# Two-layer transformer with circuit embedding, quaternion attention, gated and expert FFNs

A Trainium2 kernel in raw Bass, and a series of changes to it. Each change is traced through the code, then its result is given.

The kernel embeds 8 sequences of 256 tokens from a simulated circuit into `H`, 16 tiles of 128 rows by 192 columns, and adds to it two attention layers and two feed-forward layers. Each engine runs one hand-written stream, and counting semaphores order every exchange between them. In the first attention Tensor, Scalar, Vector and Sync walk the same `STEPS` at different lags; two PSUM banks rotate among the small "misc" products, counted by `misc_full` and `misc_free0` or `misc_free1`. Vector turns the moments in `mv` into `rstd` and `nmr` before each normalization. In the feed-forward layers Sync loads weights, GpSimd prepares their splits, Tensor multiplies groups of four tiles, Scalar applies Gelu or Silu, and Vector adds the results into `H`.

## The inputs

The reference program's inputs, by name, type and shape:

~~~text
x: int32 [8, 256]
L0_tok_quantum_params: float32 [8000, 3, 6, 2]
L0_tok_post_w: float32 [192, 6]
L0_tok_post_b: float32 [192]
L0_attn_wqkv_r: float32 [48, 144]
L0_attn_wqkv_i: float32 [48, 144]
L0_attn_wqkv_j: float32 [48, 144]
L0_attn_wqkv_k: float32 [48, 144]
L0_attn_wp_r: float32 [48, 48]
L0_attn_wp_i: float32 [48, 48]
L0_attn_wp_j: float32 [48, 48]
L0_attn_wp_k: float32 [48, 48]
L0_attn_bp: float32 [192]
L0_ffn_fc1_w: float32 [768, 192]
L0_ffn_fc1_b: float32 [768]
L0_ffn_fc2_w: float32 [192, 768]
L0_ffn_fc2_b: float32 [192]
L0_ffn_gate_pair: float32 [6, 2, 192]
L0_ffn_atom_in_w: float32 [5, 768, 192]
L0_ffn_atom_in_b: float32 [5, 768]
L0_ffn_atom_out_w: float32 [5, 192, 768]
L0_ffn_atom_out_b: float32 [5, 192]
L0_ffn_balance_bias: float32 [6, 2]
L1_ffn_router_w: float32 [192, 8]
L1_ffn_w_gate: float32 [8, 192, 192]
L1_ffn_w_up: float32 [8, 192, 192]
L1_ffn_w_down: float32 [8, 192, 192]
L1_ffn_ws_gate: float32 [192, 768]
L1_ffn_ws_up: float32 [192, 768]
L1_ffn_ws_down: float32 [768, 192]
L1_ffn_sg_w: float32 [192, 1]
L1_ffn_sg_b: float32 [1]
~~~

## The kernel

This version passes the check below. Parts that the changes do not touch are left out, as marked.

~~~python
import math
from contextlib import ExitStack
import numpy as np
import concourse.bass as bass
from concourse import mybir
from concourse.alu_op_type import AluOpType as ALU
F32 = mybir.dt.float32
F32R = mybir.dt.float32r
I32 = mybir.dt.int32
ACT = mybir.ActivationFunctionType
AX = mybir.AxisListType
P = 128
B, SEQ, D = 8, 256, 192
TPB = SEQ // P
NT = B * TPB
DA, DB = P, D - P
NQ, NL = 6, 3
NANG = NL * 2 * NQ
VOCAB = 8000
EPS = 1e-5
TWO_PI = 2.0 * math.pi
PI_SAFE = 3.1415925
ROUND = 1.5 * 2.0 ** 23
TWO_PI_HI = 6.28125
TWO_PI_LO = TWO_PI - TWO_PI_HI
EVW = 32
NBANK = 512
def angle(layer, rz, q0=0, n=NQ):
    at = (2 * layer + rz) * NQ + q0
    return slice(at, at + n)
class Chain:
    def __init__(self, eng, sem):
        self.eng, self.sem, self.n = eng, sem, 0
    def __call__(self, ins):
        self.n += 1
        ins.then_inc(self.sem, 1)
        self.eng.wait_ge(self.sem, self.n)
    def go(self, ins):
        self.n += 1
        ins.then_inc(self.sem, 1)
        return self.n
    def after(self, n):
        self.eng.wait_ge(self.sem, n)
def moments(eng, link, buf, tiles):
    for t in tiles:
        n = link.go(eng.bn_stats(buf["st"][:, t, :], buf["H"][:, t, :]))
    for i, t in enumerate(tiles):
        link.after(n - len(tiles) + 1 + i)
        m = link.go(eng.bn_aggr(buf["mv"][:, t, :], buf["st"][:, t, :]))
    link.after(m)
def statistics_on_vector(eng, link, sem, buf, stage):
    mv, rstd, nmr = buf["mv"], buf["rstd"], buf["nmr"]
    eng.tensor_scalar(rstd[:, :], mv[:, :, 1], EPS, None, ALU.add).then_inc(sem["var_ready"], 1)
    eng.wait_ge(sem["std_ready"], stage + 1)
    link(eng.reciprocal(rstd[:, :], rstd[:, :]))
    link(eng.scalar_tensor_tensor(nmr[:, :], mv[:, :, 0], -1.0, rstd[:, :], ALU.mult, ALU.mult))
def root_on_scalar(eng, sem, buf, stage):
    eng.wait_ge(sem["var_ready"], stage + 1)
    eng.activation(buf["rstd"][:, :], buf["rstd"][:, :], ACT.Sqrt).then_inc(sem["std_ready"], 1)
def five(eng, out, w, xa, xb, cols, stationary_is_weight):
    pairs = [(w[0], xa[:, 0, cols]), (w[1], xa[:, 0, cols]), (w[0], xa[:, 1, cols]), (w[2], xb[:, cols]), (w[3], xb[:, cols])]
    for n, (ww, xx) in enumerate(pairs):
        a, b = (ww, xx) if stationary_is_weight else (xx, ww)
        ins = eng.matmul(out, a, b, start=n == 0, stop=n == 4)
    return ins
def circuit_on_vector(eng, link, sem, buf):
# ... lines 67 to 69 left out
    R, ZM, XP, W, U, M = buf["R"], buf["ZM"], buf["XP"], buf["W"], buf["U"], buf["M"]
    E, PP, TZ, G, OZ, OX, evp = buf["E"], buf["PP"], buf["TZ"], buf["G"], buf["OZ"], buf["OX"], buf["evp"]
    def mul(o, a, b):
        link(v.tensor_tensor(o, a, b, ALU.mult))
    def add(o, a, b):
        link(v.tensor_tensor(o, a, b, ALU.add))
    def neg(o, a):
        link(v.tensor_scalar(o, a, -1.0, None, ALU.mult))
    def wide(a, shape):
        return a.broadcast_to(shape)
# ... lines 80 to 128 left out
    def contract(q, n):
        mul(M[:, 0:2, 0:n, :], W[:, 1::-1, 0:n, :], wide(rX[:, q, :].unsqueeze(1).unsqueeze(1), [P, 2, n, T16]))
        add(U[:, 3:0:-2, 0:n, :], W[:, 0:2, 0:n, :], M[:, 0:2, 0:n, :])
        mul(M[:, 0:2, 0:n, :], W[:, 2:4, 0:n, :], wide(R[:, 1:3, q, :].unsqueeze(2), [P, 2, n, T16]))
        mul(M[:, 2:4, 0:n, :], W[:, 2:4, 0:n, :], wide(R[:, 2:4, q, :].unsqueeze(2), [P, 2, n, T16]))
        add(U[:, 0:3:2, 0:n, :], M[:, 0:4:2, 0:n, :], M[:, 1:4:2, 0:n, :])
# ... lines 135 to 145 left out
    E_I, E_Z, E_X, E_Y = (E[:, i, :, :] for i in range(4))
    X4, Y4, I4, Z4, P1, T1 = 0, 1, 2, 3, 10, 11
    def dot(o, pairs, g=0):
        for n, (a, b) in enumerate(pairs):
            mul(o if n == 0 else G[:, g, :], a, b)
            if n:
                add(o, o, G[:, g, :])
# ... lines 153 to 189 left out
    CZ = G[:, 36:40, :]
# ... lines 191 to 247 left out
NH, HD, NC = 8, 24, 4
QD = HD // NC
NU = NC + 1
HG = 4
SROW = 3 * 32 + HD
BIAS_ROWS = 2
VBLK = 32
QSIGN = [[1, -1, -1, -1], [1, 1, -1, 1], [1, 1, 1, -1], [1, -1, 1, 1]]
VSIGN = [[1, 1, 1, 1], [1, -1, 1, -1], [1, -1, -1, 1], [1, 1, -1, -1]]
LSIGN = [[1, 1, 1, 1], [-1, 1, -1, 1], [-1, 1, 1, -1], [-1, -1, 1, 1]]
NQKV = 2 * NU * P + D
NMAX, NEXP = 3, 2
BANK_MAX, BANK_EXP, BANK_AV, BANK_MISC = 0, NMAX, NMAX + NEXP, 6
VSLOT = 4
LEAD_X, LEAD_U, LEAD_V = -12, -11, -6
LAG_MAX, LAG_EXP, LAG_AV = 8, 10, 11
LAG_PAIR, LAG_OT, LAG_PROJ = 13, 20, 22
STEPS = range(LEAD_X, NH * (B - 1) + LAG_PROJ + 1)
def head_at(s, lag):
    n = s - lag
    return (n // NH, n % NH) if 0 <= n < NH * B else None
# ... lines 269 to 288 left out
def misc_uses():
    return {item: n for n, item in enumerate(item for s in STEPS for item in misc_items(s))}
def wait_misc_done(eng, sem, n):
    eng.wait_ge(sem[f"misc_free{n % 2}"], n // 2 + 1)
def attention_on_tensor(nc, eng, sem, buf, ps):
# ... lines 294 to 296 left out
    def do_misc(item):
# ... lines 298 to 336 left out
        elif kind == "proj":
            eng.wait_ge(sem["ot_half"], b + 1)
            wait_misc_done(eng, sem, use[("ot", b)])
            for t in range(TPB):
                out = misc[:, D * t:D * t + D]
                eng.matmul(out, buf["ot"][:, P * t:P * t + P], buf["wp"][:, 0, :], start=True, stop=False)
                ins = eng.matmul(out, buf["ot"][0:DB, SEQ + P * t:SEQ + P * t + P], buf["wp"][0:DB, 1, :],
                                 start=False, stop=True)
        ins.then_inc(sem["misc_full"], 1)
    def scores_for_max(b, h, k):
        t, cp = k // 2, k % 2
        n = 4 * (NH * b + h) + k
        if n >= NMAX:
            eng.wait_ge(sem["mx_done"], n - NMAX + 1)
        for c in (2 * cp, 2 * cp + 1):
            ins = eng.matmul(ps[:, BANK_MAX + n % NMAX, SEQ * (c % 2):SEQ * (c % 2) + SEQ],
                             QK[0:SROW, b % 2, c, h, P * t:P * t + P], QK[0:SROW, b % 2, NC, h, :],
                             start=True, stop=True)
        ins.then_inc(sem["p1_full"], 1)
    def scores_for_exp(b, h, k):
        t, cp = k // 2, k % 2
        n = 4 * (NH * b + h) + k
        if n >= NEXP:
            eng.wait_ge(sem["exp_done"], n - NEXP + 1)
        eng.matmul(ps[:, BANK_EXP + n % NEXP, :], QK[0:SROW + BIAS_ROWS, b % 2, NC, h, P * t:P * t + P],
                   QK[0:SROW + BIAS_ROWS, b % 2, 2 * cp:2 * cp + 2, h, :], start=True, stop=True).then_inc(sem["p2_full"], 1)
    def values(b, h):
        n = NH * b + h
# ... lines 365 to 374 left out
        ins.then_inc(sem["av_full"], 1)
    eng.wait_ge(sem["wqkv_ready"], 1)
    eng.wait_ge(sem["wp_ready"], 1)
    eng.wait_ge(sem["vs_clear"], 1)
# ... lines 379 to 402 left out
def attention_on_scalar(nc, eng, sem, buf, ps):
    use = misc_uses()
    VS, PT, OTs, HL = buf["VS"], buf["PT"], buf["OTs"], buf["HL"]
    def do_misc(item):
        n, kind, b = use[item], item[0], item[1]
        misc = ps[:, BANK_MISC + n % 2, :]
        if kind in ("x", "u", "v", "ot"):
            eng.wait_ge(sem["misc_full"], n + 1)
        if kind == "x":
            if b:
                eng.wait_ge(sem["misc_full"], use[("v", b - 1)] + 1)
            eng.activation(buf["xa"][:, 0, :], misc[:, 0:SEQ], ACT.Copy).then_inc(sem["hi_ready"], 1)
            eng.activation(buf["xb"][0:DB, :], misc[0:DB, SEQ:2 * SEQ], ACT.Copy).then_inc(sem["hi_ready"], 1)
        elif kind == "u":
            u = item[2]
            if b >= 2 and u == 0:
                for j in range(HG):
                    eng.wait_ge(sem[f"qk_in{b % 2}{j}"], 96 * (b // 2))
            eng.activation(HL[:, b % 2, 0, u, :, :].rearrange("p g n -> p (g n)"), misc, ACT.Copy).then_inc(sem["hi_ready"], 1)
        elif kind == "v":
            if b >= VSLOT:
                eng.wait_ge(sem["av_full"], NH * (b - VSLOT + 1))
            for t in range(TPB):
                src = misc[:, D * t:D * t + D].rearrange("p (h a e) -> p h a e", h=NH, e=QD)
                eng.activation(VS[:, b % VSLOT, t, :, :, 0:QD], src, ACT.Copy)\
                   .then_inc(sem["vs_half"] if t == 0 else sem[f"misc_free{n % 2}"], 1)
        elif kind == "ot":
            eng.activation(buf["ot"][:, 0:SEQ], misc[:, 0:SEQ], ACT.Copy).then_inc(sem["ot_half"], 1)
            eng.activation(buf["ot"][0:DB, SEQ:2 * SEQ], misc[0:DB, SEQ:2 * SEQ], ACT.Copy).then_inc(sem[f"misc_free{n % 2}"], 1)
    def exponentials(b, h, k):
        t, cp = k // 2, k % 2
        m = NH * b + h
        n = 4 * m + k
        eng.wait_ge(sem["p2_full"], n + 1)
        if m >= 2 and k == 0:
            eng.wait_ge(sem["av_full"], m - 1)
        eng.activation(PT[:, m % 2, t, 2 * cp:2 * cp + 2, :].rearrange("p c n -> p (c n)"), ps[:, BANK_EXP + n % NEXP, :],
                       ACT.Exp, scale=float(HD) ** -0.5).then_inc(sem["exp_done"], 1)
    def copy_out(b, h):
        n = NH * b + h
        eng.wait_ge(sem["av_full"], n + 1)
        if n >= 4:
            m = n - 4
            eng.wait_ge(sem["misc_full"], use[("pair", m // NH, m % NH // 2)] + 1)
        eng.activation(OTs[:, h % 4, :], ps[:, BANK_AV, 0:SEQ], ACT.Copy).then_inc(sem["av_out"], 1)
    for s in STEPS:
        x, v = head_at(s, LAG_EXP), head_at(s, LAG_AV)
# ... lines 450 to 463 left out
def attention_on_vector(nc, eng, link, sem, buf, ps):
    use = misc_uses()
    H, HL = buf["H"], buf["HL"]
    hi_seen = [0]
    def hi(n=1):
        hi_seen[0] += n
        eng.wait_ge(sem["hi_ready"], hi_seen[0])
    def normalize(b):
        if b >= 2:
            eng.wait_ge(sem["misc_full"], use[("x", b - 2)] + 1)
        for t in range(TPB):
            k = TPB * b + t
# ... lines 476 to 481 left out
    def do_misc(item):
# ... lines 483 to 494 left out
        elif kind == "pair":
            k = item[2]
            eng.wait_ge(sem["misc_full"], n + 1)
            G = misc.rearrange("p (g e) -> p g e", e=8)
            link(eng.reciprocal(buf["rec"][:, :], G[:, 0:64:NC, QD]))
            link(eng.tensor_tensor(buf["rs"][:, :, :, :], buf["rec"][:, :].rearrange("p (k c) -> p k c", c=NC).unsqueeze(3).broadcast_to([P, 4, NC, NC]),
                                   buf["vsign"][:, :, :].unsqueeze(1).broadcast_to([P, 4, NC, NC]), ALU.mult))
            TM = buf["TM"]
# ... lines 503 to 511 left out
            if b and k == 0:
                eng.wait_ge(sem["misc_full"], use[("ot", b - 1)] + 1)
            dst = buf["o"][:, :, 2 * HD * k:2 * HD * k + 2 * HD].rearrange("p t (h a e) -> p h t a e", h=2, a=NC)
            m = lambda a: a.rearrange("p (h t) a e -> p h t a e", h=2)
            eng.tensor_tensor(dst, m(T0), m(T3[:, :, ::-1, :]), ALU.add).then_inc(sem["o_ready"], 1)
            eng.wait_ge(sem["o_ready"], 4 * b + k + 1)
        elif kind == "max":
            eng.wait_ge(sem["misc_full"], n + 1)
            if b:
                eng.wait_ge(sem["nm_in"], 32 * b)
            M = NC * NH
            eng.tensor_scalar(buf["nm"][0:M, 0, :], misc[0:M, 0:SEQ], -1.0, None, ALU.mult).then_inc(sem["nm_ready"], 1)
            eng.wait_ge(sem["nm_ready"], b + 1)
            eng.scalar_tensor_tensor(buf["nm"][0:M, 1, :], misc[0:M, 0:SEQ], -1.0, buf["nm"][0:M, 0, :].bitcast(F32),
                                     ALU.mult, ALU.subtract).then_inc(free, 1)
        elif kind == "proj":
            eng.wait_ge(sem["misc_full"], n + 1)
            eng.wait_ge(sem["bp_added"], b + 1)
            dst = H[:, TPB * b:TPB * b + TPB, :]
            eng.tensor_tensor(dst, misc[:, 0:TPB * D].rearrange("p (t d) -> p t d", t=TPB), dst, ALU.add).then_inc(free, 1)
            wait_misc_done(eng, sem, n)
            moments(eng, link, buf, range(TPB * b, TPB * b + TPB))
    def maximum(b, h, k):
        t, cp = k // 2, k % 2
        n = 4 * (NH * b + h) + k
        if b >= 2 and h == 0 and k == 0:
            eng.wait_ge(sem["misc_full"], use[("max", b - 2)] + 1)
        eng.wait_ge(sem["p1_full"], n + 1)
        eng.reduce_max(buf["mx"][:, b % 2, t, :].rearrange("p (c h) -> p c h", h=NH)[:, 2 * cp:2 * cp + 2, h],
                       ps[:, BANK_MAX + n % NMAX, :].rearrange("p (c n) -> p c n", c=2), AX.X).then_inc(sem["mx_done"], 1)
    normalize(0)
    for s in STEPS:
        m = head_at(s, 0)
        items = misc_items(s)
        if m:
            for k in range(3):
                maximum(*m, k)
# ... lines 549 to 556 left out
def attention_on_sync(nc, eng, sem, buf):
# ... lines 558 to 560 left out
    for s in STEPS:
        if ("max", (s - LAG_MAX) // NH) in misc_items(s):
# ... lines 563 to 565 left out
            if b >= 2:
                eng.wait_ge(sem["p2_full"], 4 * NH * (b - 1))
            for k in range(2):
                eng.dma_start(QK[SROW + k:SROW + k + 1, b % 2, 0:NC, :, :].bitcast(F32),
# ... lines 570 to 572 left out
        if n % 2 == 0 and 0 <= b < B:
            wait_misc_done(eng, sem, use[("u", b, NU - 1)])
            wait_misc_done(eng, sem, use[("u", b, NU - 2)])
            if b >= 2:
                eng.wait_ge(sem["p2_full"], 4 * (NH * (b - 2) + 2 * j + 2))
            for blk, parts in ((0, [(0, 0, NU)]), (1, [(1, 0, NC), (0, NC, NU)]), (2, [(0, 0, NC), (1, NC, NU)]), (3, [(1, 0, NU)])):
                for half, u0, u1 in parts:
                    eng.dma_start(QK[32 * blk:32 * blk + HD, b % 2, u0:u1, 2 * j:2 * j + 2, :].rearrange("r u g n -> r u (g n)").bitcast(F32),
                                  HL[32 * j:32 * j + HD, b % 2, half, u0:u1, :, :].rearrange("r u g n -> r u (g n)").bitcast(F32)).then_inc(sem[f"qk_in{b % 2}{j}"], 16)
GT = 4
NG = NT // GT
GW = GT * P
SPLIT = (True, False, True)
HI_BASE = (0, 2 * NG, 3 * NG)
def transposed_on_vector(eng, link, sem, buf, ps, k):
    H, xn = buf["H"], buf[f"xn{k}"]
    for t in range(NT):
        eng.tensor_scalar(xn[:, t, :], H[:, t, :], buf["rstd"][:, t:t + 1], buf["nmr"][:, t:t + 1],
                          ALU.mult, ALU.add).then_inc(sem["xt_xn"], 1)
    if SPLIT[k]:
        xa, xb = buf[f"xa{k}"], buf[f"xb{k}"]
        for g in range(NG):
            cols, bank = slice(GW * g, GW * g + GW), 2 * (g % 2)
            eng.wait_ge(sem["xt_hi"], HI_BASE[k] + 2 * (g + 1))
            eng.tensor_tensor(xa[:, 1, cols], ps[:, bank, :], xa[:, 0, cols].bitcast(F32), ALU.subtract).then_inc(sem["xt_lo"], 1)
            eng.tensor_tensor(xb[DB:P, cols], ps[0:DB, bank + 1, :], xb[0:DB, cols].bitcast(F32), ALU.subtract).then_inc(sem["xt_free"], 1)
# ... lines 599 to 609 left out
def transposed_on_scalar(eng, sem, buf, ps, k):
    for g in range(NG):
        cols, bank = slice(GW * g, GW * g + GW), 2 * (g % 2)
        eng.wait_ge(sem["xt_full"], NG * k + g + 1)
        if SPLIT[k]:
            eng.activation(buf[f"xa{k}"][:, 0, cols], ps[:, bank, :], ACT.Copy).then_inc(sem["xt_hi"], 1)
            eng.activation(buf[f"xb{k}"][0:DB, cols], ps[0:DB, bank + 1, :], ACT.Copy).then_inc(sem["xt_hi"], 1)
        else:
            eng.activation(buf["xtA"][:, cols], ps[:, bank, :], ACT.Copy).then_inc(sem["xt_hi"], 1)
            eng.activation(buf["xtB"][:, cols], ps[0:DB, bank + 1, :], ACT.Copy).then_inc(sem["xt_free"], 1)
def x_ready(eng, sem, k, g):
    eng.wait_ge(sem["xt_free"], NG * k + g + 1)
    eng.wait_ge(sem["xt_hi"], HI_BASE[k] + (2 if SPLIT[k] else 1) * (g + 1))
    if SPLIT[k]:
        eng.wait_ge(sem["xt_lo"], NG * (k // 2) + g + 1)
def load_runs(eng, dst, src, sem):
    eng.dma_start(dst[:, 0, :], src[0:DA, :]).then_inc(sem, 16)
    for half in range(2):
        eng.dma_start(dst[DB * half:DB * half + DB, 1, :], src[DA:D, :]).then_inc(sem, 16)
HF = 768
MF = HF // P
NCLS, NA = 6, 5
NCT = B * NCLS
LEFT = 3
def classes_of(atom):
    return slice(2 * atom, 2 * atom + 2) if atom < LEFT else slice(atom - LEFT, NCLS, 2)
def ffn0_on_sync(eng, sem, buf, io):
    eng.wait_ge(sem["misc_full"], misc_uses()[("v", B - 1)] + 1)
    load_runs(eng, buf["w1f"], io["fc1"], sem["w1_in"])
    eng.dma_start(buf["w2"][:, :, :], io["fc2"].rearrange("(m p) d -> p m d", p=P)).then_inc(sem["w2_in"], 16)
    eng.wait_ge(sem["p2_full"], 4 * NH * (B - 1))
    eng.dma_start(buf["b1"][:, :], io["fc1_b"]).then_inc(sem["b1_in"], 16)
    eng.dma_start(buf["b2"][:, :], io["fc2_b"].partition_broadcast(P)).then_inc(sem["b2_in"], 16)
    eng.dma_start(buf["gp"][0:NCT, :, :], io["gate_pair"]).then_inc(sem["gate_in"], 16)
    eng.dma_start(buf["bal"][0:NCT, :], io["balance"]).then_inc(sem["gate_in"], 16)
    eng.dma_start(buf["aob"][0:NCT, :, :], io["atom_out_b"]).then_inc(sem["aob_in"], 16)
    eng.dma_start(buf["ain"][:, :, 0, :], io["atom_in"][:, 0:DA, :].rearrange("a p h -> p a h")).then_inc(sem["ain_in"], 16)
    eng.dma_start(buf["ain"][0:DB + 1, :, 1, :], io["atom_in"][:, DA:D + 1, :].rearrange("a p h -> p a h")).then_inc(sem["ain_in"], 16)
    eng.wait_ge(sem["p2_full"], 4 * NH * B)
    eng.dma_start(buf["aout"][:, :, :, :], io["atom_out"].rearrange("a (m p) d -> p a m d", p=P)).then_inc(sem["aout_in"], 16)
    wait_misc_done(eng, sem, len(misc_uses()) - 1)
    for b in range(B):
        eng.dma_start(buf["hc"][NCLS * b:NCLS * b + NCLS, :], buf["H"][0:NCLS, TPB * b, :]).then_inc(sem["hc_in"], 16)
    for b in range(B):
        eng.wait_ge(sem["xt_xn"], TPB * b + 1)
        eng.dma_start(buf["xc"][NCLS * b:NCLS * b + NCLS, :], buf["xn0"][0:NCLS, TPB * b, :]).then_inc(sem["xc_in"], 16)
    eng.wait_ge(sem["cls_done"], 1)
    for b in range(B):
        eng.wait_ge(sem["f0_add"], TPB * b + 1)
        eng.dma_start(buf["H"][0:NCLS, TPB * b, :], buf["hc"][NCLS * b:NCLS * b + NCLS, :]).then_inc(sem["h2_in"], 16)
def ffn0_on_gpsimd(eng, link, sem, buf):
    W, wf = buf["w1"], buf["w1f"]
    eng.wait_ge(sem["w1_in"], 48)
    link(eng.tensor_copy(W[:, 0:4:2, :], wf[:, :, :]))
    eng.tensor_tensor(W[:, 1:4:2, :], wf[:, :, :], W[:, 0:4:2, :].bitcast(F32), ALU.subtract).then_inc(sem["w1_ready"], 1)
    wait_misc_done(eng, sem, len(misc_uses()) - 1)
    eng.memset(buf["mh"][:, :, :, :], 0.0).then_inc(sem["mh_zero"], 1)
    eng.memset(buf["xct"][:, :, :], 1.0).then_inc(sem["xct_ones"], 1)
    eng.wait_ge(sem["b2_in"], 16)
    eng.wait_ge(sem["hc_in"], 16 * B)
    for t in range(0, NT, 2):
        eng.wait_ge(sem["xt_xn"], t + 2)
        tiles = buf["H"][:, t:t + 2, :]
        eng.tensor_tensor(tiles, tiles, buf["b2"][:, :].unsqueeze(1).broadcast_to([P, 2, D]), ALU.add).then_inc(sem["b2_added"], 1)
def ffn0_on_tensor(eng, sem, buf, ps):
    w1, w2, hid, mh, ident = buf["w1"], buf["w2"], buf["hid0"], buf["mh"], buf["ident"]
    xct = buf["xct"]
    transposed_on_tensor(eng, sem, buf, ps, 0)
    def hidden(g):
        x_ready(eng, sem, 0, g)
        for m in range(MF):
            n = MF * g + m
            if n >= 2:
                eng.wait_ge(sem["f0_act"], n - 1)
            five(eng, ps[:, 4 + n % 2, :], [w1[:, s, P * m:P * m + P] for s in range(4)], buf["xa0"], buf["xb0"],
                 slice(GW * g, GW * g + GW), True).then_inc(sem["f0_full"], 1)
    def down(g):
        eng.wait_ge(sem["f0_act"], MF * (g + 1))
        for t in range(GT):
            n = GT * g + t
            if n >= 2:
                eng.wait_ge(sem["f0_add"], n - 1)
            for m in range(MF):
                ins = eng.matmul(ps[:, 6 + n % 2, 0:D], hid[:, g % 2, m, P * t:P * t + P], w2[:, m, :],
                                 start=m == 0, stop=m == MF - 1)
            ins.then_inc(sem["f0_out"], 1)
    eng.wait_ge(sem["w1_ready"], 1)
    hidden(0)
    eng.wait_ge(sem["xc_in"], 16 * B)
    eng.wait_ge(sem["xt_free"], NG)
    eng.transpose(ps[:, 0, 0:NCT], buf["xc"][0:NCT, 0:DA], ident[0:NCT, 0:NCT])
    eng.transpose(ps[0:DB, 0, 64:64 + NCT], buf["xc"][0:NCT, DA:D], ident[0:NCT, 0:NCT]).then_inc(sem["xct_psum"], 1)
# ... lines 702 to 704 left out
    for a in range(NA):
        n = 2 if a < LEFT else 3
        if a >= 2:
            eng.wait_ge(sem["atom_act"], sum(2 if x < LEFT else 3 for x in range(a - 1)))
        xs = [xct[0:k, r, :].rearrange("k (b n) -> k b n", n=NCLS)[:, :, classes_of(a)] for r, k in ((0, P), (1, DB + 1))]
        for m in range(MF):
# ... lines 711 to 729 left out
def ffn0_on_scalar(eng, sem, buf, ps):
# ... lines 731 to 734 left out
    eng.activation(buf["ge"][0:NCT, :], buf["gl"][0:NCT, :], ACT.Exp).then_inc(sem["gate_exp"], 1)
    eng.wait_ge(sem["b1_in"], 16)
    def gelus(g):
        for m in range(MF):
            n = MF * g + m
            eng.wait_ge(sem["f0_full"], n + 1)
            if g >= 2:
                eng.wait_ge(sem["f0_out"], GT * (g - 1))
            eng.activation(buf["hid0"][:, g % 2, m, :], ps[:, 4 + n % 2, :], ACT.Gelu, bias=buf["b1"][:, m:m + 1]).then_inc(sem["f0_act"], 1)
    gelus(0)
    eng.wait_ge(sem["xct_psum"], 1)
    eng.wait_ge(sem["xct_ones"], 1)
    eng.activation(buf["xct"][:, 0, :], ps[:, 0, 0:NCT], ACT.Copy).then_inc(sem["xct_ready"], 1)
    eng.activation(buf["xct"][0:DB, 1, :], ps[0:DB, 0, 64:64 + NCT], ACT.Copy).then_inc(sem["xct_ready"], 1)
    gelus(1)
    eng.wait_ge(sem["mh_zero"], 1)
# ... lines 751 to 761 left out
def ffn0_on_vector(eng, link, sem, buf, ps):
    wait_misc_done(eng, sem, len(misc_uses()) - 1)
    statistics_on_vector(eng, link, sem, buf, 1)
    transposed_on_vector(eng, link, sem, buf, ps, 0)
    xc, gp, gq, gs, gl, ge, gr = (buf[n] for n in ("xc", "gp", "gq", "gs", "gl", "ge", "gr"))
    C = slice(0, NCT)
# ... lines 768 to 788 left out
    def adds(g):
        for t in range(GT):
            n = GT * g + t
            eng.wait_ge(sem["f0_out"], n + 1)
            eng.wait_ge(sem["b2_added"], n // 2 + 1)
            eng.tensor_tensor(buf["H"][:, n, :], ps[:, 6 + n % 2, 0:D], buf["H"][:, n, :], ALU.add).then_inc(sem["f0_add"], 1)
            if n % TPB:
                eng.wait_ge(sem["f0_add"], n + 1)
                moments(eng, link, buf, [n])
    adds(0)
# ... lines 799 to 808 left out
SCW = 3 * P
# ... lines 810 to 812 left out
    def scores(b):
        x_ready(eng, sem, 1, b // 2)
        if b >= 2:
            eng.wait_ge(sem["a1_masked"], b - 1)
        for t, (at, w) in enumerate(((0, P), (P, 2 * P))):
            rows, cols = slice(SEQ * b + P * t, SEQ * b + P * t + P), slice(SEQ * b, SEQ * b + w)
            out = ps[:, 4 + b % 2, at:at + w]
            eng.matmul(out, A[:, rows], A[:, cols], start=True, stop=False)
            ins = eng.matmul(out, Bm[:, rows], Bm[:, cols], start=False, stop=True)
        ins.then_inc(sem["a1_scores"], 1)
# ... lines 823 to 839 left out
def attn1_on_scalar(eng, sem, buf, ps):
    transposed_on_scalar(eng, sem, buf, ps, 1)
    for b in range(B):
# ... lines 843 to 849 left out
        if b >= 2:
            eng.wait_ge(sem["a1_av"], b - 1)
        eng.activation(buf["pt1"][:, b % 2, :], ps[:, 6, 0:SCW], ACT.Copy).then_inc(sem["a1_pt"], 1)
def attn1_on_vector(eng, link, sem, buf, ps):
    eng.wait_ge(sem["h2_in"], 16 * B)
# ... lines 855 to 858 left out
    def mask(b):
        eng.wait_ge(sem["a1_scores"], b + 1)
        if b >= 2:
            eng.wait_ge(sem["a1_exp"], 2 * (b - 1))
        eng.scalar_tensor_tensor(buf["sc1"][:, b % 2, :], ps[:, 4 + b % 2, 0:SCW], float(D) ** -0.5, buf["mask"][:, :],
                                 ALU.mult, ALU.add).then_inc(sem["a1_masked"], 1)
        eng.wait_ge(sem["a1_masked"], b + 1)
        link(eng.reduce_max(buf["m1"][:, b % 2, 0:1], buf["sc1"][:, b % 2, 0:P], AX.X))
        link(eng.reduce_max(buf["m1"][:, b % 2, 1:2], buf["sc1"][:, b % 2, P:SCW], AX.X))
        eng.tensor_scalar(buf["m1"][:, b % 2, :], buf["m1"][:, b % 2, :], -1.0, None, ALU.mult).then_inc(sem["a1_shift"], 1)
# ... lines 869 to 877 left out
        for t in range(TPB):
            h = buf["H"][:, TPB * b + t, :]
            eng.scalar_tensor_tensor(h, ps[:, 7, D * t:D * t + D], buf["rec1"][:, t:t + 1], h, ALU.mult, ALU.add).then_inc(sem["a1_add"], 1)
        eng.wait_ge(sem["a1_add"], TPB * (b + 1))
        moments(eng, link, buf, range(TPB * b, TPB * b + TPB))
NE, TOPK = 8, 2
HE, HS = D, HF
HALL = NE * HE + HS
MR, MA = NE * HE // P, HALL // P
RW = NE + 2
LOROW = 32
NGATE = NE + 1
WC = HF // 2
NWC = 2 * HALL // WC
def ffn1_on_sync(eng, sem, buf, io):
    eng.wait_ge(sem["f0_add"], NT)
    eng.wait_ge(sem["h2_in"], 16 * B)
    eng.dma_start(buf["wd"][:, :, :], io["w_down"].rearrange("(m p) d -> p m d", p=P)).then_inc(sem["wd_in"], 16)
    eng.dma_start(buf["sgb"][:, :], io["sg_b"].partition_broadcast(P)).then_inc(sem["sgb_in"], 16)
    load_runs(eng, buf["wrf"], io["router"], sem["wr_in"])
    for n in range(NWC):
        if n >= 2:
            eng.wait_ge(sem["wgu_ready"], n - 1)
        load_runs(eng, buf["wgf"][:, n % 2, :, :], io["w_gate_up"][:, WC * n:WC * n + WC], sem[f"wgu_in{n % 2}"])
def ffn1_on_gpsimd(eng, link, sem, buf, io):
    eng.wait_ge(sem["f0_add"], NT)
    eng.wait_ge(sem["h2_in"], 16 * B)
    eng.dma_start(buf["sel"][0:2 * LOROW, :, :], io["select"]).then_inc(sem["sel_in"], 16)
    eng.memset(buf["mask"][:, :], 0.0).then_inc(sem["mask_zero"], 1)
    eng.wait_ge(sem["mask_zero"], 1)
    for k in (0, 2):
        tile = buf["mask"][:, P * k:P * k + P]
        eng.affine_select(out=tile, in_=tile, compare_op=ALU.is_ge, fill=-1e9, base=0, pattern=[[-1, P]],
                          channel_multiplier=1).then_inc(sem["mask_ready"], 1)
    eng.memset(buf["gt"][:, :].bitcast(F32), 0.0).then_inc(sem["gt_zero"], 1)
    eng.wait_ge(sem["wr_in"], 48)
    link(eng.tensor_copy(buf["wr"][:, 0:4:2, :], buf["wrf"][:, :, :]))
    eng.tensor_tensor(buf["wr"][:, 1:4:2, :], buf["wrf"][:, :, :], buf["wr"][:, 0:4:2, :].bitcast(F32), ALU.subtract).then_inc(sem["wr_ready"], 1)
    for n in range(NWC):
        eng.wait_ge(sem[f"wgu_in{n % 2}"], 48 * (n // 2 + 1))
        cols, wf, W = slice(WC * n, WC * n + WC), buf["wgf"][:, n % 2, :, :], buf["wgu"]
        link(eng.tensor_copy(W[:, 0:4:2, cols], wf))
        eng.tensor_tensor(W[:, 1:4:2, cols], wf, W[:, 0:4:2, cols].bitcast(F32), ALU.subtract).then_inc(sem["wgu_ready"], 1)
    for g in range(NG):
        for m in range(MA):
            n = MA * g + m
            eng.wait_ge(sem["f1_prod"], n + 1)
            eng.wait_ge(sem["f1_gb"], gb_count(g, m))
            if g:
                eng.wait_ge(sem["f1_out"], GT * g)
            gb = buf["gb"][:, m % 2, :] if m < MR else buf["gbs"][:, :]
            eng.tensor_tensor(buf["hid1"][:, m, :], buf["prod"][:, n % 2, :], gb, ALU.mult).then_inc(sem["f1_hid"], 1)
def gb_count(g, m):
    return (MR + 1) * g + min(m, MR) + 1
def ffn1_on_tensor(eng, sem, buf, ps):
# ... lines 933 to 940 left out
    def gate_up(g, m):
        n = MA * g + m
        cols = slice(GW * g, GW * g + GW)
        if n >= 2:
            eng.wait_ge(sem["f1_silu"], n - 1)
        five(eng, ps[:, n % 2, :], [W[:, s, P * m:P * m + P] for s in range(4)], buf["xa2"], buf["xb2"], cols, True)\
            .then_inc(sem["f1_gate"], 1)
        if n >= 2:
            eng.wait_ge(sem["f1_prod"], n - 1)
        five(eng, ps[:, 2 + n % 2, :], [W[:, s, HALL + P * m:HALL + P * m + P] for s in range(4)], buf["xa2"], buf["xb2"], cols, True)\
            .then_inc(sem["f1_up"], 1)
    def spread(g, m):
        k = (MR + 1) * g + m
        if k >= 2:
            eng.wait_ge(sem["f1_gb"], k - 1)
        eng.matmul(ps[:, 4 + k % 2, :], buf["sel"][0:2 * LOROW, m, :], buf["gt"][0:2 * LOROW, GW * g:GW * g + GW],
                   start=True, stop=True).then_inc(sem["f1_spread"], 1)
    def down(g):
        for t in range(GT):
            n = GT * g + t
            if n >= 2:
                eng.wait_ge(sem["f1_add"], n - 1)
            eng.wait_ge(sem["f1_hid"], MA * (g + 1))
            for m in range(MA):
                ins = eng.matmul(ps[:, 6 + n % 2, 0:D], hid[:, m, P * t:P * t + P], wd[:, m, :], start=m == 0, stop=m == MA - 1)
            ins.then_inc(sem["f1_out"], 1)
    eng.wait_ge(sem["wd_in"], 16)
    for g in range(NG):
        for m in range(MA):
# ... lines 970 to 972 left out
            if g == 0 and m == 1:
                eng.wait_ge(sem["gates_ready"], 1)
                for t in range(NT):
# ... lines 976 to 978 left out
                    if t % GT == GT - 1:
                        ins.then_inc(sem["gt_psum"], 1)
                eng.wait_ge(sem["gt_done"], NG)
                eng.wait_ge(sem["sel_in"], 16)
                spread(g, 0)
                spread(g, 1)
            elif (g or m > 1) and m <= MR:
                spread(g, m)
        down(g)
def ffn1_on_scalar(eng, sem, buf, ps):
    transposed_on_scalar(eng, sem, buf, ps, 2)
    eng.wait_ge(sem["router_shift"], 1)
    eng.activation(buf["rl"][:, :, :], buf["rl"][:, :, :], ACT.Exp).then_inc(sem["router_exp"], 1)
    for k in range(NG):
        rows = slice(0, NGATE)
        cols = slice(GW * k, GW * k + GW)
        eng.wait_ge(sem["gt_zero"], 1)
        eng.wait_ge(sem["gt_psum"], k + 1)
        eng.activation(buf["gt"][rows, cols], ps[rows, 6 + k % 2, :], ACT.Copy).then_inc(sem["gt_hi"], 1)
    for g in range(NG):
        for m in range(MA):
            n = MA * g + m
            eng.wait_ge(sem["f1_gate"], n + 1)
            if n >= 2:
                eng.wait_ge(sem["f1_prod"], n - 1)
            eng.activation(buf["sg"][:, n % 2, :], ps[:, n % 2, :], ACT.Silu).then_inc(sem["f1_silu"], 1)
            if m <= MR:
                k = (MR + 1) * g + m
                eng.wait_ge(sem["f1_spread"], k + 1)
                last = MA * g + m - 2 if m < MR else MA * g - 1
                if last >= 0:
                    eng.wait_ge(sem["f1_hid"], last + 1)
                dst = buf["gb"][:, m % 2, :] if m < MR else buf["gbs"][:, :]
                eng.activation(dst, ps[:, 4 + k % 2, :], ACT.Copy).then_inc(sem["f1_gb"], 1)
def ffn1_on_vector(eng, link, sem, buf, ps):
    statistics_on_vector(eng, link, sem, buf, 3)
    transposed_on_vector(eng, link, sem, buf, ps, 2)
    rl, mx, ga, cmp, rk = (buf[n] for n in ("rl", "rmx", "ga", "cmp", "rk"))
    eng.wait_ge(sem["router_psum"], 1)
    eng.wait_ge(sem["sgb_in"], 16)
    R = ps[:, 4, 0:NT * RW].rearrange("p (t r) -> p t r", r=RW)
    link(eng.reduce_max(mx[:, :], R[:, :, 0:NE], AX.X))
    link(eng.tensor_tensor(rl[:, :, 0:NE], R[:, :, 0:NE], mx[:, :].unsqueeze(2).broadcast_to([P, NT, NE]), ALU.subtract))
    eng.tensor_scalar(rl[:, :, NE], R[:, :, NE], buf["sgb"][:, 0:1], -1.0, ALU.add, ALU.mult).then_inc(sem["router_shift"], 1)
    eng.wait_ge(sem["router_exp"], 1)
    link(eng.tensor_scalar(mx[:, :], rl[:, :, NE], 1.0, None, ALU.add))
    link(eng.reciprocal(ga[:, :, NE], mx[:, :]))
    for e in range(NE):
        q = rl[:, :, e:e + 1].broadcast_to([P, NT, NE])
        link(eng.tensor_tensor(cmp[:, :, e, :], rl[:, :, 0:NE], q, ALU.is_gt))
    for e in range(1, NE):
        q = rl[:, :, e:e + 1].broadcast_to([P, NT, e])
        link(eng.tensor_tensor(cmp[:, :, e, 0:e], rl[:, :, 0:e], q, ALU.is_ge))
    link(eng.reduce_sum(rk[:, :, :], cmp[:, :, :, :], AX.X))
    link(eng.tensor_scalar(rk[:, :, :], rk[:, :, :], float(TOPK), None, ALU.is_lt))
    link(eng.tensor_tensor(rk[:, :, :], rk[:, :, :], rl[:, :, 0:NE], ALU.mult))
    link(eng.reduce_sum(mx[:, :], rk[:, :, :], AX.X))
    link(eng.reciprocal(mx[:, :], mx[:, :]))
    link(eng.tensor_scalar(buf["oma"][:, :], ga[:, :, NE], -1.0, 1.0, ALU.mult, ALU.add))
    link(eng.tensor_tensor(mx[:, :], mx[:, :], buf["oma"][:, :], ALU.mult))
    eng.tensor_tensor(ga[:, :, 0:NE], rk[:, :, :], mx[:, :].unsqueeze(2).broadcast_to([P, NT, NE]), ALU.mult).then_inc(sem["gates_ready"], 1)
    def product(n):
        eng.wait_ge(sem["f1_up"], n + 1)
        eng.wait_ge(sem["f1_silu"], n + 1)
        if n >= 2:
            eng.wait_ge(sem["f1_hid"], n - 1)
        eng.tensor_tensor(buf["prod"][:, n % 2, :], ps[:, 2 + n % 2, :], buf["sg"][:, n % 2, :], ALU.mult).then_inc(sem["f1_prod"], 1)
    for k in range(NG):
        eng.wait_ge(sem["gt_hi"], k + 1)
        rows, cols = slice(0, NGATE), slice(GW * k, GW * k + GW)
        eng.tensor_tensor(buf["gt"][LOROW:LOROW + NGATE, cols], ps[rows, 6 + k % 2, :], buf["gt"][rows, cols].bitcast(F32),
                          ALU.subtract).then_inc(sem["gt_done"], 1)
    for g in range(NG):
        for m in range(MA):
            product(MA * g + m)
        for t in range(GT):
            n = GT * g + t
            eng.wait_ge(sem["f1_out"], n + 1)
            h = buf["H"][:, n, :]
            eng.tensor_tensor(h, ps[:, 6 + n % 2, 0:D], h, ALU.add).then_inc(sem["f1_add"], 1)
SEMS = ["ids_in", "theta_in", "angles_ready", "trig_ready", "ev_ready", "ident_zero", "ident_ready", "pw_zero", "pw_in",
# ... lines 1060 to 1071 left out
def embedding_on_tensor(eng, sem, buf, ps):
# ... lines 1073 to 1079 left out
    for c in range(4):
        eng.wait_ge(sem["evt_ready"], c + 1)
        for k in range(2):
            if c >= 2:
                eng.wait_ge(sem["h_ready"], 2 * c + k - 3)
            eng.matmul(ps[:, 1 + (2 * c + k) % 4, 0:2 * D], evt[:, c, :],
                       pw[:, 2 * k:2 * k + 2, :].rearrange("p t d -> p (t d)"), start=True, stop=True).then_inc(sem["emb_psum"], 1)
def embedding_on_scalar(eng, sem, buf, ps):
    eng.wait_ge(sem["angles_ready"], 1)
    eng.activation(buf["sn"][:, :, :], buf["red"][:, 0, :, :], ACT.Sin).then_inc(sem["trig_ready"], 1)
    eng.activation(buf["cs"][:, :, :], buf["red"][:, 1, :, :], ACT.Sin).then_inc(sem["trig_ready"], 1)
    for c in range(4):
        eng.wait_ge(sem["evt_psum"], 4)
        eng.activation(buf["evt"][:, c, :], ps[:, 0, P * c:P * c + P], ACT.Copy).then_inc(sem["evt_ready"], 1)
    for i in range(8):
        eng.wait_ge(sem["emb_psum"], i + 1)
        eng.activation(buf["H"][:, 2 * i:2 * i + 2, :].rearrange("p t d -> p (t d)"), ps[:, 1 + i % 4, 0:2 * D],
                       ACT.Copy).then_inc(sem["h_ready"], 1)
def program(nc, io, out):
    ctx = ExitStack()
    with ctx:
        def alloc(scope, buf, name, shape, dt=F32):
            buf[name] = scope.enter_context(nc.sbuf_tensor(name, shape, dt))
        sem = {n: ctx.enter_context(nc.semaphore(n)) for n in SEMS}
# ... lines 1104 to 1165 left out
        ps = ctx.enter_context(nc.psum_tensor("ps", [P, 8, NBANK], F32))
        block = ctx.enter_context(nc.Block())
        @block.sync
        def _(eng):
            eng.dma_start(buf["ids"][:, :], io["ids"]).then_inc(sem["ids_in"], 16)
            for dst, name in ((buf["wf"], "wqkv"), (buf["wsg"], "wqkv_sign")):
                eng.dma_start(dst[:, 0, :], io[name][0:DA, :]).then_inc(sem["wqkv_in"], 16)
                for half in range(2):
                    eng.dma_start(dst[DB * half:DB * half + DB, 1, :], io[name][DA:D, :]).then_inc(sem["wqkv_in"], 16)
            for dst, name in ((buf["wp"], "wp"), (buf["wps"], "wp_sign")):
                eng.dma_start(dst[:, 0, :], io[name][0:DA, :]).then_inc(sem["wp_in"], 16)
                eng.dma_start(dst[0:DB, 1, :], io[name][DA:D, :]).then_inc(sem["wp_in"], 16)
            eng.dma_start(buf["bp"][:, :], io["bp"].partition_broadcast(P)).then_inc(sem["bp_in"], 16)
            eng.dma_start(buf["vsign"][:, :, :], io["vsign"].partition_broadcast(P)).then_inc(sem["vsign_in"], 16)
            eng.wait_ge(sem["pw_zero"], 1)
            for j in range(4):
# ... lines 1182 to 1189 left out
        def _(eng):
# ... lines 1191 to 1193 left out
            eng.wait_ge(sem["ids_in"], 16)
            for t in range(NT):
                eng.indirect_dma_start(buf["theta"][:, t, :], None, io["qp"],
                                       bass.IndirectOffsetOnAxis(ap=buf["ids"][:, t:t + 1], axis=0)).then_inc(sem["theta_in"], 16)
            eng.wait_ge(sem["ident_zero"], 1)
            eng.affine_select(out=buf["ident"][:, :], in_=buf["ident"][:, :], compare_op=ALU.not_equal, fill=1.0, base=0,
                              pattern=[[-1, P]], channel_multiplier=1).then_inc(sem["ident_ready"], 1)
            W, wf = buf["wqkv"], buf["wf"]
            eng.wait_ge(sem["wqkv_in"], 96)
            link(eng.tensor_tensor(wf[:, :, :], wf[:, :, :], buf["wsg"][:, :, :], ALU.mult))
            link(eng.tensor_copy(W[:, 0:4:2, :], wf[:, :, :]))
            eng.tensor_tensor(W[:, 1:4:2, :], wf[:, :, :], W[:, 0:4:2, :].bitcast(F32), ALU.subtract).then_inc(sem["wqkv_ready"], 1)
            eng.wait_ge(sem["wp_in"], 64)
            link(eng.tensor_tensor(buf["wp"][:, 0, :], buf["wp"][:, 0, :], buf["wps"][:, 0, :], ALU.mult))
            eng.tensor_tensor(buf["wp"][0:DB, 1, :], buf["wp"][0:DB, 1, :], buf["wps"][0:DB, 1, :], ALU.mult).then_inc(sem["wp_ready"], 1)
            for s in range(2):
                link(eng.memset(buf["QK"][:, s, :, :, :].rearrange("p u h n -> p (u h n)").bitcast(F32), 0.0))
                eng.memset(buf["QK"][96:P, s, NC, :, :].rearrange("p h n -> p (h n)").bitcast(F32), 1.0).then_inc(sem["qk_clear"], 1)
                eng.wait_ge(sem["qk_clear"], s + 1)
            VS = buf["VS"][:, :, :, :, :, :].rearrange("p s t h a e -> p (s t h a) e")
            link(eng.memset(VS, 0.0))
            eng.memset(VS[:, ::NC, QD:QD + 1], 1.0)\
               .then_inc(sem["vs_clear"], 1)
            eng.wait_ge(sem["bp_in"], 16)
            for b in range(B):
                eng.wait_ge(sem["xn_ready"], b + 1)
                tiles = buf["H"][:, TPB * b:TPB * b + TPB, :]
                eng.tensor_tensor(tiles, tiles, buf["bp"][:, :].unsqueeze(1).broadcast_to([P, TPB, D]), ALU.add).then_inc(sem["bp_added"], 1)
            ffn0_on_gpsimd(eng, link, sem, buf)
            ffn1_on_gpsimd(eng, link, sem, buf, io)
        @block.scalar
        def _(eng):
            embedding_on_scalar(eng, sem, buf, ps)
            root_on_scalar(eng, sem, buf, 0)
            eng.wait_ge(sem["vs_clear"], 1)
            attention_on_scalar(nc, eng, sem, buf, ps)
            root_on_scalar(eng, sem, buf, 1)
            ffn0_on_scalar(eng, sem, buf, ps)
            root_on_scalar(eng, sem, buf, 2)
            attn1_on_scalar(eng, sem, buf, ps)
            root_on_scalar(eng, sem, buf, 3)
            ffn1_on_scalar(eng, sem, buf, ps)
        @block.vector
        def _(eng):
            link = Chain(eng, sem["dve_step"])
            circuit_on_vector(eng, link, sem, buf)
            eng.wait_ge(sem["h_ready"], 8)
            moments(eng, link, buf, range(NT))
            statistics_on_vector(eng, link, sem, buf, 0)
            eng.wait_ge(sem["vsign_in"], 16)
            attention_on_vector(nc, eng, link, sem, buf, ps)
            ffn0_on_vector(eng, link, sem, buf, ps)
            attn1_on_vector(eng, link, sem, buf, ps)
            eng.wait_ge(sem["a1_add"], NT)
            ffn1_on_vector(eng, link, sem, buf, ps)
        @block.tensor
        def _(eng):
            embedding_on_tensor(eng, sem, buf, ps)
            eng.wait_ge(sem["h_ready"], 8)
            attention_on_tensor(nc, eng, sem, buf, ps)
            ffn0_on_tensor(eng, sem, buf, ps)
            attn1_on_tensor(eng, sem, buf, ps)
            ffn1_on_tensor(eng, sem, buf, ps)
def quaternion_layout(parts):
    return np.concatenate([np.concatenate([parts[r ^ c] for c in range(NC)], 1) for r in range(NC)], 0)
# ... lines 1259 to 1303 left out
def kernel(**inputs):
# ... lines 1305 to 1309 left out
    io = {n: nc.dram_tensor("in_" + n, a.shape, _mybir.dt.from_np(a.dtype), kind="ExternalInput").ap() for n, a in arrays.items()}
    o = nc.dram_tensor("out0", (B, SEQ, D), _mybir.dt.float32, kind="ExternalOutput").ap()
# ... lines 1312 to 1315 left out
~~~

## The check

Each version is built for the chip and then run in the instruction-level simulator with its race detector on. The run must end, and the outputs must be finite and agree with the reference within bounds. A version can fail by a data race (a PSUM bank conflict among them), a semaphore race, a deadlock, NaN or inf, wrong values, a read of memory that it has not written, or a refusal by the build. The simulator fills memory that was never written with NaN and refuses most reads of bytes that still belong to an earlier tile.

## Change 1, to the kernel above

~~~diff
--- before.py
+++ after.py
@@ -634,28 +634,25 @@
 def classes_of(atom):
     return slice(2 * atom, 2 * atom + 2) if atom < LEFT else slice(atom - LEFT, NCLS, 2)
 def ffn0_on_sync(eng, sem, buf, io):
-    eng.wait_ge(sem["misc_full"], misc_uses()[("v", B - 1)] + 1)
+    wait_misc_done(eng, sem, len(misc_uses()) - 1)
     load_runs(eng, buf["w1f"], io["fc1"], sem["w1_in"])
+    eng.dma_start(buf["b1"][:, :], io["fc1_b"]).then_inc(sem["b1_in"], 16)
     eng.dma_start(buf["w2"][:, :, :], io["fc2"].rearrange("(m p) d -> p m d", p=P)).then_inc(sem["w2_in"], 16)
-    eng.wait_ge(sem["p2_full"], 4 * NH * (B - 1))
-    eng.dma_start(buf["b1"][:, :], io["fc1_b"]).then_inc(sem["b1_in"], 16)
-    eng.dma_start(buf["b2"][:, :], io["fc2_b"].partition_broadcast(P)).then_inc(sem["b2_in"], 16)
     eng.dma_start(buf["gp"][0:NCT, :, :], io["gate_pair"]).then_inc(sem["gate_in"], 16)
     eng.dma_start(buf["bal"][0:NCT, :], io["balance"]).then_inc(sem["gate_in"], 16)
     eng.dma_start(buf["aob"][0:NCT, :, :], io["atom_out_b"]).then_inc(sem["aob_in"], 16)
     eng.dma_start(buf["ain"][:, :, 0, :], io["atom_in"][:, 0:DA, :].rearrange("a p h -> p a h")).then_inc(sem["ain_in"], 16)
     eng.dma_start(buf["ain"][0:DB + 1, :, 1, :], io["atom_in"][:, DA:D + 1, :].rearrange("a p h -> p a h")).then_inc(sem["ain_in"], 16)
-    eng.wait_ge(sem["p2_full"], 4 * NH * B)
     eng.dma_start(buf["aout"][:, :, :, :], io["atom_out"].rearrange("a (m p) d -> p a m d", p=P)).then_inc(sem["aout_in"], 16)
-    wait_misc_done(eng, sem, len(misc_uses()) - 1)
+    eng.dma_start(buf["b2"][:, :], io["fc2_b"].partition_broadcast(P)).then_inc(sem["b2_in"], 16)
     for b in range(B):
         eng.dma_start(buf["hc"][NCLS * b:NCLS * b + NCLS, :], buf["H"][0:NCLS, TPB * b, :]).then_inc(sem["hc_in"], 16)
     for b in range(B):
         eng.wait_ge(sem["xt_xn"], TPB * b + 1)
         eng.dma_start(buf["xc"][NCLS * b:NCLS * b + NCLS, :], buf["xn0"][0:NCLS, TPB * b, :]).then_inc(sem["xc_in"], 16)
     eng.wait_ge(sem["cls_done"], 1)
+    eng.wait_ge(sem["f0_add"], NT)
     for b in range(B):
-        eng.wait_ge(sem["f0_add"], TPB * b + 1)
         eng.dma_start(buf["H"][0:NCLS, TPB * b, :], buf["hc"][NCLS * b:NCLS * b + NCLS, :]).then_inc(sem["h2_in"], 16)
 def ffn0_on_gpsimd(eng, link, sem, buf):
     W, wf = buf["w1"], buf["w1f"]
~~~

The change makes `ffn0_on_sync` wait for the last misc item before its first load, drops its `p2_full` waits, reorders the `b1` and `b2` loads, and replaces the per-`b` `f0_add` waits by one for `NT`. Two things are to be checked: whether that first wait covers every attention access to memory the loads overwrite, and whether `f0_add` can reach `NT` before any `h2_in` increment.

`STEPS` ends at `NH * (B - 1) + LAG_PROJ`, the step of batch 7's `proj`. Item `n = len(misc_uses()) - 1` is freed by Vector's add into `H`, which itself waits for `misc_full` at `n + 1`, above the threshold of `("v", B - 1)`. Batch 7's `proj` is built from that batch's last head, so Tensor issues every `scores_for_exp` before it, and the TensorE page states that matmuls complete in program order: all 4 * 8 * 8 = 256 of them lie behind that `proj`. The new first wait therefore implies both dropped `p2_full` counts, 224 and 256, and it is the same wait that stood before the `hc` copies. Every load starts behind at least what ordered it. `b2` keeps one load, and GpSimd waits for its 16.

Vector's `adds` increments `f0_add` once per tile, 16 in all. Tile `n` needs `f0_out` and `b2_added`; behind those stand `f0_act`, `f0_full`, `b2_in`, `hc_in` and `xt_xn`. The `h2_in` waits open `attn1_on_vector`, `ffn1_on_sync` and `ffn1_on_gpsimd`, each after its engine's `ffn0` part. So 16 is reached without `h2_in`, and it implies every old threshold `TPB * b + 1`, at most 15.

Verdict: it passes the check.

Result: the version passed the check.

## Change 2, on top of change 1

~~~diff
--- before.py
+++ after.py
@@ -634,10 +634,12 @@
 def classes_of(atom):
     return slice(2 * atom, 2 * atom + 2) if atom < LEFT else slice(atom - LEFT, NCLS, 2)
 def ffn0_on_sync(eng, sem, buf, io):
-    wait_misc_done(eng, sem, len(misc_uses()) - 1)
+    eng.wait_ge(sem["misc_full"], misc_uses()[("v", B - 1)] + 1)
     load_runs(eng, buf["w1f"], io["fc1"], sem["w1_in"])
+    eng.dma_start(buf["w2"][:, :, :], io["fc2"].rearrange("(m p) d -> p m d", p=P)).then_inc(sem["w2_in"], 16)
+    eng.wait_ge(sem["p2_full"], 4 * NH * (B - 1))
     eng.dma_start(buf["b1"][:, :], io["fc1_b"]).then_inc(sem["b1_in"], 16)
-    eng.dma_start(buf["w2"][:, :, :], io["fc2"].rearrange("(m p) d -> p m d", p=P)).then_inc(sem["w2_in"], 16)
+    eng.dma_start(buf["b2"][:, :], io["fc2_b"].partition_broadcast(P)).then_inc(sem["b2_in"], 16)
     eng.dma_start(buf["gp"][0:NCT, :, :], io["gate_pair"]).then_inc(sem["gate_in"], 16)
     eng.dma_start(buf["bal"][0:NCT, :], io["balance"]).then_inc(sem["gate_in"], 16)
     eng.dma_start(buf["aob"][0:NCT, :, :], io["atom_out_b"]).then_inc(sem["aob_in"], 16)
~~~

The change starts `ffn0_on_sync` on `misc_full` instead of `wait_misc_done`, puts `w2` before a `p2_full` wait and `b1` after it, and adds a `b2` load there, the later one staying. Two things are to be checked: whether the `hc` copies read `H` only after attention's last write to it, and whether `b2_in` at 16 orders both `b2` loads before `ffn0_on_gpsimd` reads `b2`.

Before the `hc` copies `ffn0_on_sync` now waits only for `misc_full` of `("v", B - 1)` and for `p2_full` at 4 * 8 * 7 = 224. Vector's `proj` add into `H` for batch 7 follows that batch's exponentials by five steps or more, so the copy of `H[0:NCLS, 14, :]` is unordered against it. Each `b2` load adds 16 to `b2_in`, and GpSimd's wait for 16 passes after one; the DMA page says completion is not FIFO per issuing engine, so the later load can still be writing `b2`.

The `aout` load is issued ahead of both. In the kernel it stands behind `eng.wait_ge(sem["p2_full"], 4 * NH * B)`. `p2_full` counts `scores_for_exp`, whose SBUF operands are slices of `QK`, and a DMA cannot reach PSUM; the addresses are in lines left out, but that guard points to `aout` sharing memory with `QK`, and holds it off until the last reader. The version it starts from covered this with `wait_misc_done`. Now 224 releases `aout` with batch 7's 32 matmuls on `QK` slot 1 outstanding. The write races with those reads, first in queue order.

Verdict: it fails with a data race.

Result: the version failed with a data race.

~~~text
RaceCondition: Single-core race (core 0)
WRITE(aout) without proper synchronization with prior op READ(QK) which is PE instruction #1875, but this WRITE is only synchronized with PE instructions through #1872. The current op is SDMA packets on HWDGE queue of SP (qSPDynamicHW) engines 0,1,2,3,4,5,6,7,8,9,10,11,12,13,14,15 (#236 on engine 0).
Prior Instruction I-7627 :  PE Matmult wait:S[exp_done]>=225 out=[dt.float32@ps_set+1536:[[4096, 128], [1, 512]]] in=[dt.float32r@QK_set+10240:[[20480, 122], [2048, 2], [1, 256]], dt.float32r@QK_set+18560:[[20480, 122], [1, 128]]] start_tensor_calc=True stop_tensor_calc=True tile_size=(128, 128) tile_position=(0, 0)  update:S[p2_full]++1
[cut]
~~~

## Change 3, to the kernel above

~~~diff
--- before.py
+++ after.py
@@ -529,8 +529,6 @@
             eng.wait_ge(sem["bp_added"], b + 1)
             dst = H[:, TPB * b:TPB * b + TPB, :]
             eng.tensor_tensor(dst, misc[:, 0:TPB * D].rearrange("p (t d) -> p t d", t=TPB), dst, ALU.add).then_inc(free, 1)
-            wait_misc_done(eng, sem, n)
-            moments(eng, link, buf, range(TPB * b, TPB * b + TPB))
     def maximum(b, h, k):
         t, cp = k // 2, k % 2
         n = 4 * (NH * b + h) + k
@@ -634,12 +632,10 @@
 def classes_of(atom):
     return slice(2 * atom, 2 * atom + 2) if atom < LEFT else slice(atom - LEFT, NCLS, 2)
 def ffn0_on_sync(eng, sem, buf, io):
-    eng.wait_ge(sem["misc_full"], misc_uses()[("v", B - 1)] + 1)
+    wait_misc_done(eng, sem, len(misc_uses()) - 1)
     load_runs(eng, buf["w1f"], io["fc1"], sem["w1_in"])
+    eng.dma_start(buf["b1"][:, :], io["fc1_b"]).then_inc(sem["b1_in"], 16)
     eng.dma_start(buf["w2"][:, :, :], io["fc2"].rearrange("(m p) d -> p m d", p=P)).then_inc(sem["w2_in"], 16)
-    eng.wait_ge(sem["p2_full"], 4 * NH * (B - 1))
-    eng.dma_start(buf["b1"][:, :], io["fc1_b"]).then_inc(sem["b1_in"], 16)
-    eng.dma_start(buf["b2"][:, :], io["fc2_b"].partition_broadcast(P)).then_inc(sem["b2_in"], 16)
     eng.dma_start(buf["gp"][0:NCT, :, :], io["gate_pair"]).then_inc(sem["gate_in"], 16)
     eng.dma_start(buf["bal"][0:NCT, :], io["balance"]).then_inc(sem["gate_in"], 16)
     eng.dma_start(buf["aob"][0:NCT, :, :], io["atom_out_b"]).then_inc(sem["aob_in"], 16)
@@ -1206,6 +1202,8 @@
             eng.wait_ge(sem["wp_in"], 64)
             link(eng.tensor_tensor(buf["wp"][:, 0, :], buf["wp"][:, 0, :], buf["wps"][:, 0, :], ALU.mult))
             eng.tensor_tensor(buf["wp"][0:DB, 1, :], buf["wp"][0:DB, 1, :], buf["wps"][0:DB, 1, :], ALU.mult).then_inc(sem["wp_ready"], 1)
+            eng.wait_ge(sem["wqkv_ready"], 1)
+            eng.wait_ge(sem["h_ready"], 8)
             for s in range(2):
                 link(eng.memset(buf["QK"][:, s, :, :, :].rearrange("p u h n -> p (u h n)").bitcast(F32), 0.0))
                 eng.memset(buf["QK"][96:P, s, NC, :, :].rearrange("p h n -> p (h n)").bitcast(F32), 1.0).then_inc(sem["qk_clear"], 1)
@@ -1238,7 +1236,6 @@
             link = Chain(eng, sem["dve_step"])
             circuit_on_vector(eng, link, sem, buf)
             eng.wait_ge(sem["h_ready"], 8)
-            moments(eng, link, buf, range(NT))
             statistics_on_vector(eng, link, sem, buf, 0)
             eng.wait_ge(sem["vsign_in"], 16)
             attention_on_vector(nc, eng, link, sem, buf, ps)
~~~

The change removes two `moments` calls and a `wait_misc_done` on Vector, delays the GpSimd clears of `QK` and `VS` behind `wqkv_ready` and `h_ready`, and edits `ffn0_on_sync`'s opening waits and its `b1` and `b2` loads. Two things are to be checked: whether `mv` holds current moments whenever `statistics_on_vector` or `normalize` depends on them, and whether `b2_in` reaches the 16 that `ffn0_on_gpsimd` awaits.

`mv` gets its values from `bn_aggr` inside `moments`, which reads `H`. `H` is complete only with the eighth `h_ready`. In the kernel, Vector waits for that count, runs `moments(eng, link, buf, range(NT))` over all 16 tiles, and then enters `statistics_on_vector(eng, link, sem, buf, 0)`. With that call deleted, the first instruction after the wait is `eng.tensor_scalar(rstd[:, :], mv[:, :, 1], EPS, None, ALU.add)`. The calls to `moments` that stay, in `adds` and `attn1_on_vector`, run after attention. So the read takes all 16 variances from memory that has not been written. On a chip too, `rstd` would not come from moments of `H`. The deleted `moments` after `proj` would leave stage 1 without fresh values as well, but stage 0 is reached first.

`ffn0_on_sync` issued one `b2` load, worth 16 on `b2_in`. The diff deletes it and puts back only `b1`, so `b2_in` stays at 0 and GpSimd's `eng.wait_ge(sem["b2_in"], 16)` cannot pass. That deadlock lies in `ffn0`, behind the whole attention; Vector's read of `mv` comes before it.

Verdict: it reads memory that it has not written, or goes out of bounds.

Result: the version read memory that it had not written, or went out of bounds.

~~~text
RuntimeError: Attempt to read data for sbuf tensor mv (id: 9) accessed memory that's uninitialized
~~~
